# A change to a kernel

A Trainium2 kernel in raw Bass. Each change is traced through the code before it is run; then its result is given, and at the end why.

## The inputs

From the reference program:

~~~python
kernel_name = 'mk_vit_tower_d2_tok_img256_r4_7b4a01'
~~~

The reference program's inputs, by name, type and shape:

~~~text
x: float32 [64, 3, 224, 224]
L0_tok_W: float32 [64, 768]
L0_tok_b: float32 [64]
L0_attn_Wq: float32 [512, 64]
L0_attn_Wk: float32 [512, 64]
L0_attn_Wv: float32 [512, 64]
L0_attn_Wo: float32 [64, 512]
L0_ffn_Wg: float32 [64, 8]
L0_ffn_bg: float32 [8]
L0_ffn_bias: float32 [8]
L0_ffn_W1: float32 [8, 64, 128]
L0_ffn_b1: float32 [8, 128]
L0_ffn_W2: float32 [8, 128, 64]
L0_ffn_b2: float32 [8, 64]
L1_attn_q_weight: float32 [64, 64]
L1_ffn_Wr: float32 [64, 64]
L1_ffn_br: float32 [64]
L1_ffn_W1: float32 [64, 64, 128]
L1_ffn_b1: float32 [64, 128]
L1_ffn_W2: float32 [64, 128, 64]
L1_ffn_b2: float32 [64, 64]
~~~

## The kernel

This version passes the check below. Parts that the changes do not touch are left out, as marked.

~~~python
from contextlib import ExitStack
import concourse.bass as bass
from concourse import mybir
F32 = mybir.dt.float32
F16 = mybir.dt.float16
BF16 = mybir.dt.bfloat16
I32 = mybir.dt.int32
U32 = mybir.dt.uint32
ALU = mybir.AluOpType
ACT = mybir.ActivationFunctionType
AX = mybir.AxisListType.X
PATCH = 16
EPS = 1e-5
NEG = -1e30
B2ROW = 96
# ... lines 16 to 23 stand in the diff
    def wait(self):
        self.eng.wait_ge(self.sem, self.n * self.per + self.done)
    def end(self):
        assert self.done == self.per, (self.done, self.per)
def vit_tower(nc, x, tokW, tokb, Wq, Wk, Wv, WoT, Wg, bg, bias, W1, b1, b1T, W2, b2,
              qw, Wr, br, E1W, out):
    NIMG, CH, HH, WW = x.shape
    NH, NW = HH // PATCH, WW // PATCH
    L = NH * NW
    LB = L // 2
    NPAIR = NIMG // 2
    T = NIMG * L
    NBLK = T // LB
    E = tokb.shape[0]
    KR = CH * PATCH
    HEADS = Wq.shape[0] // E
    SUB = 2 * HEADS
    X0, HID = W1.shape[0], W1.shape[2]
# ... lines 42 to 46 left out
    ROW = E + 2
    FAR = 2.0 ** 20
    SC_V, SC_0, SC_R = 64.0, 256.0, 16.0
    assert E == 64 and LB <= 128 and HID == 128 and L % 2 == 0 and 2 * T < FAR and X1 * CAP < 2 ** 24
    with ExitStack() as ctx:
        def sb(name, shape, dt=F32):
            return ctx.enter_context(nc.sbuf_tensor(name, shape, dt))
        def sem(name):
            return ctx.enter_context(nc.semaphore(name))
        def bank(name):
            return ctx.enter_context(nc.psum_tensor(name, [128, 512], F32))
        ps_s = [bank("ps_s0"), bank("ps_s1")]
        ps_u, ps_t, ps_o, ps_e = bank("ps_u"), bank("ps_t"), bank("ps_o"), bank("ps_e")
# ... lines 60 to 66 stand in the diff
        before = sb("before", [128, 128], BF16)
        ones16 = sb("ones16", [128, 128], BF16)
# ... lines 69 to 71 left out
        ident16 = sb("ident16", [LB, LB], F16)
# ... lines 73 to 84 left out
        v16 = sb("v16", [128, HEADS * E], F16)
        wg16 = sb("wg16", [128, X0], F16)
        w116 = sb("w116", [128, X0 * HID], F16)
        qw16 = sb("qw16", [128, 128], F16)
        wr16 = sb("wr16", [128, X1], F16)
# ... lines 90 to 98 stand in the diff
        xin = sb("xin", [128, NH, WW])
        NA = 4
        h_a = sb("h_a", [128, L])
# ... lines 102 to 106 left out
        xh_a = sb("xh_a", [128, 2 * L], F16)
        xl_a = sb("xl_a", [128, 2 * L], F16)
        vt = sb("vt", [LB, 4, HEADS * E])
# ... lines 110 to 117 left out
        pt = [sb(f"pt{i}", [LB, 3 * LB]) for i in range(NA)]
        h_b = sb("h_b", [128, L])
# ... lines 120 to 132 left out
        eone = sb("eone", [LB, 4])
        gates = sb("gates", [LB, 4, 2])
# ... lines 135 to 142 stand in the diff
        th = [sb(f"th{i}", [LB, 2 * L]) for i in range(2)]
        colsum = sb("colsum", [128, 1])
        half = sb("half", [128, L])
        hres = sb("hres", [LB, NBLK, E])
        rows = sb("rows", [LB, 8, ROW])
# ... lines 148 to 153 left out
        posi = sb("posi", [LB, 8], U32)
# ... lines 155 to 172 left out
        CB = 8
# ... lines 174 to 176 left out
        w_qk, w_vo, w_rest, w_emb, w_misc = sem("w_qk"), sem("w_vo"), sem("w_rest"), sem("w_emb"), sem("w_misc")
        zeroed, consts, pool_c, emb_zero = sem("zeroed"), sem("consts"), sem("pool_c"), sem("emb_zero")
        g_mm, g_hi, g_lo, prep = sem("g_mm"), sem("g_hi"), sem("g_lo"), sem("prep")
        raw_free, bias_mm = sem("raw_free"), sem("bias_mm")
        x_in, emb_done, h_ready, hb_ready = sem("x_in"), sem("emb_done"), sem("h_ready"), sem("hb_ready")
        a_vs, a_rs, b_vs, b_rs = sem("a_vs"), sem("a_rs"), sem("b_vs"), sem("b_rs")
        a_rb, a_rbs, b_rb, b_rbs, pa_self, pb_self = sem("a_rb"), sem("a_rbs"), sem("b_rb"), sem("b_rbs"), sem("pa_self"), sem("pb_self")
        a_cen, a_sq, a_var, a_x, a_self = sem("a_cen"), sem("a_sq"), sem("a_var"), sem("a_x"), sem("a_self")
        v_mm, v_evac, u_mm, u_hi, u_lo = sem("v_mm"), sem("v_evac"), sem("u_mm"), sem("u_hi"), sem("u_lo")
# ... lines 186 to 193 stand in the diff
        cnt_mm, cum_in, cum_mm, past_in, meta_mm, meta_done, fill_out, d_self = sem("cnt_mm"), sem("cum_in"), sem("cum_mm"), sem("past_in"), sem("meta_mm"), sem("meta_done"), sem("fill_out"), sem("d_self")
        x_tile = [sem(f"x_tile{i}") for i in range(NB2)]
        xT_mm, xT_sb, zt_mm, hT_sb, yt_mm, yo_done = sem("xT_mm"), sem("xT_sb"), sem("zt_mm"), sem("hT_sb"), sem("yt_mm"), sem("yo_done")
        y_out = [sem(f"y_out{i}") for i in range(NB2)]
        y_in = [sem(f"y_in{i}") for i in range(2)]
        ys_done, fin_done = sem("ys_done"), sem("fin_done")
# ... lines 200 to 208 stand in the diff
        def x_rows(img):
            return x[img:img + 1] if isinstance(img, int) else x[bass.ds(img, 1)]
        @block.sync
        def _(sp):
            def load_images(n):
                for img in range(2):
                    for c in range(CH):
                        src = x_rows(2 * n + img)[:, c].rearrange("o (a p) w -> p (o a) w", p=PATCH)
                        r = 64 * img + c * PATCH
                        sp.dma_start(xin[r:r + PATCH], src).then_inc(x_in, 16)
# ... lines 219 to 229 left out
            for r in range(2):
                lo, hi = 64 * r, 64 * r + E
                sp.dma_start(raw2[lo:hi, 0:X0], Wg).then_inc(w_misc, 16)
                sp.dma_start(raw2[lo:hi, X0:X0 + X1], Wr).then_inc(w_misc, 16)
# ... lines 234 to 240 stand in the diff
            sp.dma_start(brb[:], br.partition_broadcast(LB)).then_inc(w_misc, 16)
            sp.wait_ge(g_mm, 2)
# ... lines 243 to 246 left out
                         WoT.rearrange("(h d) e -> d h e", d=E)).then_inc(w_vo, 16)
            sp.wait_ge(g_mm, 3)
# ... lines 249 to 279 stand in the diff
            FG = 16
            with sp.Fori(0, X1 // FG) as e:
                alone(sp)
# ... lines 283 to 288 left out
            def load_tiles(g, reuse):
                src = metai[0:1, g] if isinstance(g, int) else metai[0:1, bass.ds(g, 1)].rearrange("o g i k -> o (g i) k")
# ... lines 291 to 306 left out
            def load_y(s, i, reuse):
                if reuse:
                    sp.wait_ge(ys_done, s - 1)
                for c in range(2):
                    src = y_d[bass.ds(T * c + s * (CB * LB), CB * LB)].rearrange("(b p) e -> p b e", p=LB)
# ... lines 312 to 330 left out
        def _(pool):
# ... lines 332 to 334 left out
            def own(ins):
                ins.then_inc(pool_c, 1)
                made[0] += 1
                pool.wait_ge(pool_c, made[0])
            def diagonal(m, fill, base=0):
                n = m.shape[1]
                return pool.affine_select(out=m, in_=m, compare_op=ALU.not_equal, fill=fill, base=base,
                                          pattern=[[-1, n]], channel_multiplier=1)
            own(pool.memset(ident[:], 0.0))
            diagonal(ident[:], 1.0).then_inc(consts, 1)
            for img in range(2):
                own(pool.memset(center[img][:], 0.0))
                own(pool.memset(center[img][64 * img:64 * img + 64], -1.0 / E))
                for c in range(2):
                    part = center[img][64 * img:64 * img + 64, 64 * c:64 * c + 64]
# ... lines 350 to 353 left out
            pool.affine_select(out=before[:], in_=before[:], compare_op=ALU.is_gt, fill=0.0, base=0,
                               pattern=[[1, 128]], channel_multiplier=-1).then_inc(consts, 1)
            pool.memset(ones16[:], 1.0).then_inc(consts, 1)
            own(pool.memset(upto[:], 1.0))
            pool.affine_select(out=upto[:], in_=upto[:], compare_op=ALU.is_ge, fill=0.0, base=0,
                               pattern=[[1, X1]], channel_multiplier=-1).then_inc(consts, 1)
            pool.memset(onesf[:], 1.0).then_inc(consts, 1)
            pool.memset(ones_row[:], 1.0).then_inc(consts, 1)
            pool.memset(power[:], -0.5).then_inc(consts, 1)
# ... lines 363 to 368 stand in the diff
            pool.memset(tail[:, E + 1:E + 2], FAR).then_inc(consts, 1)
            pool.memset(seen[:], 0.0).then_inc(consts, 1)
            pool.memset(seen16[:], 0.0).then_inc(consts, 1)
            def pool_stage_a(n, k):
                pool.wait_ge(e1_done, SUB * n + k + 1)
                alone(pool)
                view = e1[k % NA][:].rearrange("p b m -> p (b m)")
# ... lines 376 to 387 stand in the diff
                P.add(pool.tensor_tensor(st[:], st[:], power[0:LB], ALU.pow))
                P.wait()
                alone(pool)
                P.add(pool.tensor_copy(sth[:, 0, :], st[:]))
                P.wait()
                pool.tensor_tensor(sth[:, 1, :], st[:], sth[:, 0, :], ALU.subtract).then_inc(done, 1)
            def rstd_a(n):
                pool.wait_ge(a_vs, n + 1)
                PA.start(n)
                rstd(PA, st_a, sth_a, a_rs)
            def rstd_b(n, r):
                pool.wait_ge(b_vs, 3 * n + r + 1)
# ... lines 400 to 422 stand in the diff
                pool.indirect_dma_start(out=y_d, out_offset=bass.IndirectOffsetOnAxis(ap=dst[i][:, 0:1], axis=0),
                                        in_=yo[i][:], in_offset=None, bounds_check=2 * T - 1, oob_is_err=False).then_inc(y_out[i], 16)
            with pool.Fori(0, NTILE // NB2) as g:
# ... lines 426 to 429 left out
        def _(pe):
# ... lines 431 to 440 left out
            for h in range(HEADS):
                last = mm(ps_u[:, E * h:E * h + E], wq[:, h], wo[:, h], start=True, stop=True)
# ... lines 443 to 449 stand in the diff
            pe.wait_ge(prep, PREP)
            pe.wait_ge(g_lo, 3)
            def embed(n, part):
                if part == 0:
# ... lines 454 to 459 stand in the diff
                              start=px == 0, stop=px == PATCH - 1)
                if part == 7:
                    last.then_inc(emb_done, 1)
# ... lines 463 to 475 left out
            def start_a(n, step):
                if step == 0:
                    pe.wait_ge(h_ready, n + 1)
                    if not (isinstance(n, int) and n == 0):
                        pe.wait_ge(e1_done, SUB * n)
                    else:
                        pe.wait_ge(g_lo, 3)
                    centered(ps_s[0], h_a[:]).then_inc(a_cen, 1)
                if step == 1:
                    pe.wait_ge(a_sq, n + 1)
                    variances(ps_s[1], sq_a).then_inc(a_var, 1)
                if step == 2:
# ... lines 488 to 500 stand in the diff
                mm(ps_u[:, 0:2 * L], g16[:, h, :], xl_a[:], start=False, stop=True).then_inc(u_mm, 1)
# ... lines 502 to 509 stand in the diff
                for b in range(2):
                    uu = u[:, img * L + LB * b:img * L + LB * b + LB]
                    mm(ps_s[k % 2][0:LB, L * b:L * b + L], uu, xh_a[:, sl], start=True, stop=False)
                    last = mm(ps_s[k % 2][0:LB, L * b:L * b + L], uu, xl_a[:, sl], start=False, stop=True)
# ... lines 514 to 520 stand in the diff
                last.then_inc(t_mm, 1)
# ... lines 522 to 531 stand in the diff
            def stage_b(n, j):
                X, Y = ps_b
                if j in (0, 22, 36):
                    r = {0: 0, 22: 1, 36: 2}[j]
# ... lines 536 to 542 stand in the diff
                        pe.wait_ge(h3_done, n + 1)
                    centered(X, h_b[:]).then_inc(b_cen, 1)
# ... lines 545 to 550 stand in the diff
                    spread(Y, sth_b).then_inc(b_rb, 1)
                if j == 5:
                    pe.wait_ge(b_x, 3 * n + 1)
                    for c in range(4):
                        mm(X[0:LB, X0 * c:X0 * c + X0], xh_b[:, LB * c:LB * c + LB], wg16[:], start=True, stop=False)
                        last = mm(X[0:LB, X0 * c:X0 * c + X0], xl_b[:, LB * c:LB * c + LB], wg16[:], start=False, stop=True)
                    last.then_inc(g0_mm, 1)
# ... lines 558 to 570 stand in the diff
                        pe.wait_ge(hid_done, X0 * n + e)
                        for img in range(2):
                            last = mm(Y[64 * img:64 * img + E, 0:L], w2s[:, e - 1, :], hid[(e - 1) % 2][:, img * L:img * L + L],
                                      start=False, stop=e == X0, skip_group_check=True)
                        last.then_inc(y_mm, 1)
# ... lines 576 to 585 left out
                if j in (31, 32):
                    img = j - 31
# ... lines 588 to 613 left out
                if j == 46:
                    pe.wait_ge(chosen_done, n + 1)
                    for c in range(4):
                        o = Y[0:LB, X1 * c:X1 * c + X1]
                        mm(o, ones16[0:LB, 0:LB], seen16[:], start=True, stop=False)
                        for d in range(c):
# ... lines 620 to 657 stand in the diff
                round_(t + 1, True, t, t + 2)
            round_(NPAIR - 1, True, NPAIR - 2, None)
            round_(NPAIR, False, NPAIR - 1, None)
            pe.wait_ge(rows_done, NPAIR)
# ... lines 662 to 703 left out
        def _(act):
            def copy(dest, src, scale=1.0):
                return act.activation(dest, src, ACT.Copy, scale=scale)
            for g in range(2):
                act.wait_ge(g_mm, g + 1)
                copy(g16[:, 4 * g:4 * g + 4, :].rearrange("p h i -> p (h i)"), ps_s[g][:], E ** -0.5).then_inc(g_hi, 1)
            act.wait_ge(g_mm, 3)
            copy(v16[:], ps_u[:], SC_V).then_inc(g_hi, 1)
            act.wait_ge(consts, CONSTS)
            act.wait_ge(w_emb, 64)
            def start_a(n, step):
# ... lines 715 to 721 stand in the diff
                if step == 1:
                    act.wait_ge(a_var, n + 1)
                    act.activation(st_a[:], ps_s[1][0:LB, 0:4], ACT.Identity, bias=eps[0:LB, 0:1]).then_inc(a_vs, 1)
                if step == 2:
# ... lines 726 to 734 stand in the diff
            def exp1(n, k):
                act.wait_ge(max_done, SUB * n + k + 1)
                if not (isinstance(n, int) and n == 0 and k < NA):
                    act.wait_ge(e2_done, SUB * n + k - NA + 1)
# ... lines 739 to 756 left out
            def stage_b(n, j):
                X, Y = ps_b
                if j in (0, 23, 37):
                    r = {0: 0, 23: 1, 37: 2}[j]
                    act.wait_ge(b_cen, 3 * n + r + 1)
                    act.activation(sq_b[:], X[:, 0:2 * L], ACT.Square).then_inc(b_sq, 1)
                if j in (1, 25, 39):
                    r = {1: 0, 25: 1, 39: 2}[j]
                    act.wait_ge(b_var, 3 * n + r + 1)
                    act.activation(st_b[:], Y[0:LB, 0:4], ACT.Identity, bias=eps[0:LB, 0:1]).then_inc(b_vs, 1)
                if j in (3, 27, 42):
                    act.wait_ge(b_rb, 3 * n + {3: 0, 27: 1, 42: 2}[j] + 1)
                    copy(rs_b[:], Y[:, 0:2 * L]).then_inc(b_rbs, 1)
                if j in (7, 46):
                    act.wait_ge(*((g0_dif, n + 1) if j == 7 else (g1_dif, n + 1)))
# ... lines 772 to 780 stand in the diff
                    act.wait_ge(x3_mm, n + 1)
                    copy(x3t[:].rearrange("p c e -> p (c e)"), Y[0:LB, 0:4 * E]).then_inc(x3_sb, 1)
                if j in (32, 33):
                    img = j - 32
                    act.wait_ge(s3_mm, 2 * n + img + 1)
                    act.activation(th[img][:], ps_b[img][0:LB, 0:2 * L], ACT.Tanh, scale=0.5).then_inc(th_done, 1)
                if j == 45:
                    act.wait_ge(h3T_mm, n + 1)
                    if not (isinstance(n, int) and n == 0):
                        act.wait_ge(rows_out, 16 * 8 * n)
                    src = X[0:LB, 256:512].rearrange("p (c e) -> p c e", e=E)
                    for choice in range(2):
                        copy(rows[:].rearrange("p (c o) r -> p c o r", o=2)[:, :, choice, 0:E], src)
                    dest = hres[:, 4 * n:4 * n + 4, :] if isinstance(n, int) else hres[:, bass.ds(4 * n, 4), :]
                    for img in range(2):
# ... lines 796 to 813 stand in the diff
                        if 0 <= k - 1 < SUB:
# ... lines 815 to 831 stand in the diff
                    act.wait_ge(yt_mm, t - 1)
# ... lines 833 to 839 left out
        @block.vector
# ... lines 841 to 857 stand in the diff
                ins.then_inc(d_self, 1)
                chain[0] += 1
                dve.wait_ge(d_self, chain[0])
# ... lines 861 to 878 left out
            own(last)
            own(dve.memset(xT[0][E:E + 1, :], 1.0))
# ... lines 881 to 886 stand in the diff
                    A.add(dve.tensor_tensor(xf_a[:], ps_s[0][:, 0:2 * L], rs_a[:], ALU.mult))
                    A.wait()
                    A.add(dve.tensor_copy(xh_a[:], xf_a[:]))
                    A.wait()
                    dve.tensor_tensor(xl_a[:], xf_a[:], xh_a[:], ALU.subtract).then_inc(a_x, 1)
            def u_lo_step(n, h):
                dve.wait_ge(u_hi, HEADS * n + h + 1)
                u = us[h % 2]
                dve.tensor_tensor(u[64:128], ps_u[64:128, 0:2 * L], u[64:128], ALU.subtract).then_inc(u_lo, 1)
# ... lines 896 to 902 left out
            def scale_step(n, k):
# ... lines 904 to 906 left out
                for b in range(2):
                    part = p2[k % NA][:, LB * b:LB * b + LB * (b + 1)]
# ... lines 909 to 933 left out
            def stage_b(n, j):
                X, Y = ps_b
# ... lines 936 to 951 left out
                if j == 8:
                    dve.wait_ge(g0_exp, n + 1)
                    gate_weights()
                    B.add(dve.tensor_tensor(weighed[:, :, 0:X0], onehot[:, :, 0:X0],
# ... lines 956 to 970 stand in the diff
                if j == 30:
                    dve.wait_ge(q_hi, n + 1)
                    dve.tensor_tensor(q16[64:128], X[64:128, 0:2 * L], q16[64:128], ALU.subtract).then_inc(q_lo, 1)
# ... lines 974 to 991 left out
                if j == 47:
# ... lines 993 to 1007 left out
                    B.wait()
                    B.add(dve.tensor_copy(posi[:], posf[:]))
                    B.add(dve.reduce_sum(added[:], chosen[:].rearrange("p c x -> p x c"), AX))
                    B.wait()
                    B.add(dve.tensor_tensor(seen[:], seen[:], added[:], ALU.add))
# ... lines 1013 to 1030 stand in the diff
                        if 0 <= k - 1 < SUB:
# ... lines 1032 to 1052 stand in the diff
            own(dve.tensor_scalar(less[:], steps[:], cnt[:, 0:1], None, ALU.is_lt))
            dve.reduce_sum(ntl[:], less[:], AX).then_inc(cum_in, 1)
            own(dve.tensor_tensor(fillf[:], ps_b[1][0:1, 0:X1], region[0:1, :], ALU.add))
# ... lines 1056 to 1105 left out
def kernel(**inputs):
# ... lines 1107 to 1111 left out
    E, K = i["L0_tok_W"].shape
    CH = i["x"].shape[1]
    X, _, HID = i["L1_ffn_W1"].shape
# ... lines 1115 to 1140 left out
~~~

## The check

Each version is built for the chip and then run in the instruction-level simulator with its race detector on. The run must end, and the outputs must be finite and agree with the reference within bounds. A version can fail by a data race, a semaphore race, a deadlock, NaN or inf, wrong values, a read of memory that it has not written, or a refusal by the build. The simulator fills memory that was never written with NaN and refuses most reads of bytes that still belong to an earlier tile.

## Change 1, to the kernel above

~~~diff
--- before.py
+++ after.py
@@ -16,8 +16,8 @@
 class Chain:
     def __init__(self, eng, sem, per_round):
         self.eng, self.sem, self.per, self.n, self.done = eng, sem, per_round, 0, 0
-    def start(self, n):
-        self.n, self.done = n, 0
+    def start(self, n, done=0):
+        self.n, self.done = n, done
     def add(self, instruction):
         instruction.then_inc(self.sem, 1)
         self.done += 1
@@ -60,7 +60,6 @@
         ps_b = [bank("ps_b0"), bank("ps_b1")]
         rows_d = nc.dram_tensor("rows_scratch", (X1 * CAP + TILE, ROW), F32).ap()
         y_d = nc.dram_tensor("y_scratch", (2 * T, E), F32).ap()
-        gate_d = nc.dram_tensor("gate_scratch", (NPAIR, X0, 2 * L), F32).ap()
         ident = sb("ident", [128, 128])
         center = [sb("center_a", [128, 128]), sb("center_b", [128, 128])]
         average = sb("average", [128, 128])
@@ -90,9 +89,9 @@
         w2s = sb("w2s", [HID, X0, E])
         b1raw = sb("b1raw", [HID, X0])
         nb1 = sb("nb1", [HID, X0])
-        b1diag = sb("b1diag", [HID, X0, X0])
-        b2raw = sb("b2raw", [X0, E])
-        b2p = sb("b2p", [X0, E])
+        b1diag = sb("b1diag", [HID, X0, 2 * X0])
+        b2raw = sb("b2raw", [2 * X0, E])
+        b2p = sb("b2p", [2 * X0, E])
         bgb = sb("bgb", [LB, 2, X0])
         brb = sb("brb", [LB, X1])
         tail = sb("tail", [TILE, ROW])
@@ -135,8 +134,11 @@
         onehot = sb("onehot", [LB, 8, X1])
         weighed = sb("weighed", [LB, 8, X1])
         comb = sb("comb", [LB, 4, X0])
-        combT = sb("combT", [X0, 2 * L])
-        combB = sb("combB", [128, X0, 2 * L])
+        comb16 = sb("comb16", [LB, 4, 2 * X0], F16)
+        combT = sb("combT", [2 * X0, 2 * L])
+        combT16 = sb("combT16", [2 * X0, 2 * L], F16)
+        pick = sb("pick", [2 * X0, X0, 128], F16)
+        gate = [sb(f"gate{i}", [HID, 2 * L]) for i in range(2)]
         hid = [sb(f"hid{i}", [HID, 2 * L]) for i in range(2)]
         q16 = sb("q16", [128, 2 * L], F16)
         x3t = sb("x3t", [LB, 4, E])
@@ -186,8 +188,8 @@
         s_mm, max_done, e1_done, mask_done, r1_done = sem("s_mm"), sem("max_done"), sem("e1_done"), sem("mask_done"), sem("r1_done")
         e2_done, p2_done, t_mm, t_evac, pv_mm = sem("e2_done"), sem("p2_done"), sem("t_mm"), sem("t_evac"), sem("pv_mm")
         b_cen, b_sq, b_var, b_x, b_self = sem("b_cen"), sem("b_sq"), sem("b_var"), sem("b_x"), sem("b_self")
-        g0_mm, g0_dif, g0_exp, comb_done, cT_mm, cT_sb = sem("g0_mm"), sem("g0_dif"), sem("g0_exp"), sem("comb_done"), sem("cT_mm"), sem("cT_sb")
-        cT_out, comb_in, z_mm, hid_done, y_mm, h2_done = sem("cT_out"), sem("comb_in"), sem("z_mm"), sem("hid_done"), sem("y_mm"), sem("h2_done")
+        g0_mm, g0_dif, g0_exp, comb_done, cT_mm, cT_sb, gate_mm, gate_sb = sem("g0_mm"), sem("g0_dif"), sem("g0_exp"), sem("comb_done"), sem("cT_mm"), sem("cT_sb"), sem("gate_mm"), sem("gate_sb")
+        z_mm, hid_done, y_mm, h2_done = sem("z_mm"), sem("hid_done"), sem("y_mm"), sem("h2_done")
         q_mm, q_hi, q_lo, x3_mm, x3_sb, s3_mm, th_done = sem("q_mm"), sem("q_hi"), sem("q_lo"), sem("x3_mm"), sem("x3_sb"), sem("s3_mm"), sem("th_done")
         val_mm, h3_done, h3T_mm, h3T_sb, g1_mm, g1_dif, g1_exp = sem("val_mm"), sem("h3_done"), sem("h3T_mm"), sem("h3T_sb"), sem("g1_mm"), sem("g1_dif"), sem("g1_exp")
         chosen_done, rank_mm, rows_done, rows_out = sem("chosen_done"), sem("rank_mm"), sem("rows_done"), sem("rows_out")
@@ -200,9 +202,12 @@
         fin_out = [sem(f"fin_out{i}") for i in range(2)]
         passed = {e: sem(f"passed_{n}") for e, n in ((mybir.EngineType.SP, "sp"), (mybir.EngineType.Pool, "pool"),
                                                      (mybir.EngineType.PE, "pe"), (mybir.EngineType.DVE, "dve"))}
-        A_LINKS, B_LINKS = 2 + SUB, 33
+        A_LINKS, B_LINKS = 2 + SUB, 35
+        PARTS = [(0, 1), (3, 4), (5, 6, 7), (8, 9, 10), (12, 13), (14, 15), (16, 17), (18, 19), (20, 21, 22), (23, 24, 25),
+                 (26, 27), (28, 29, 30), (31, 32), (33, 34, 35), (36, 37), (38, 39), (41, 42, 43), (44, 45), (46,), (47,)]
+        assert len(PARTS) == SUB + 4
         PREP = 11
-        CONSTS = 18
+        CONSTS = 19
         block = ctx.enter_context(nc.Block())
         def alone(eng):
             eng.sem_inc(passed[eng.engine], 1)
@@ -234,7 +239,8 @@
                 for c in range(2):
                     sp.dma_start(raw2[lo:hi, 128 + E * c:128 + E * (c + 1)], qw).then_inc(w_misc, 16)
             sp.dma_start(b1raw[:], b1T).then_inc(w_misc, 16)
-            sp.dma_start(b2raw[:], b2).then_inc(w_misc, 16)
+            for r in range(2):
+                sp.dma_start(b2raw[X0 * r:X0 * r + X0], b2).then_inc(w_misc, 16)
             sp.dma_start(w2s[:], W2.rearrange("x h e -> h x e")).then_inc(w_misc, 16)
             sp.dma_start(bgb[:, 0, :], bg.partition_broadcast(LB)).then_inc(w_misc, 16)
             sp.dma_start(bgb[:, 1, :], bias.partition_broadcast(LB)).then_inc(w_misc, 16)
@@ -249,31 +255,15 @@
             for r in range(2):
                 sp.dma_start(raw[64 * r:64 * r + E, 0:X0 * HID].rearrange("d (x h) -> d x h", x=X0),
                              W1.rearrange("x d h -> d x h")).then_inc(w_rest, 16)
-            def sp_stage_a(n, more=True):
-                if more:
-                    sp.wait_ge(emb_done, n + 2)
-                    load_images(n + 2)
-            def sp_stage_b(n):
-                sp.wait_ge(cT_sb, n + 1)
-                sp.dma_start(gate_d[n] if isinstance(n, int) else gate_d[bass.ds(n, 1)].rearrange("o x t -> (o x) t"),
-                             combT[:]).then_inc(cT_out, 16)
-                sp.wait_ge(cT_out, 16 * (n + 1))
-                alone(sp)
-                sp.wait_ge(hid_done, X0 * n) if not (isinstance(n, int) and n == 0) else None
-                src = gate_d[n] if isinstance(n, int) else gate_d[bass.ds(n, 1)].rearrange("o x t -> (o x) t")
-                sp.dma_start(combB[:].rearrange("p x t -> p (x t)"),
-                             src.rearrange("x t -> (x t)").partition_broadcast(128)).then_inc(comb_in, 16)
+            def sp_stage_a(n):
+                sp.wait_ge(emb_done, n + 2)
+                load_images(n + 2)
             sp.wait_ge(emb_done, 1)
             load_images(1)
             sp_stage_a(0)
-            sp_stage_b(0)
             sp_stage_a(1)
             with sp.Fori(1, NPAIR - 3) as t:
-                sp_stage_b(t)
                 sp_stage_a(t + 1)
-            sp_stage_b(NPAIR - 3)
-            sp_stage_b(NPAIR - 2)
-            sp_stage_b(NPAIR - 1)
             sp.wait_ge(rows_out, 16 * 8 * NPAIR)
             sp.wait_ge(meta_done, 1)
             sp.dma_start(rows_d[X1 * CAP:X1 * CAP + TILE], tail[:]).then_inc(fill_out, 16)
@@ -363,6 +353,11 @@
             pool.memset(eps[:], EPS).then_inc(consts, 1)
             own(pool.memset(ident16[:], 0.0))
             diagonal(ident16[:], 1.0).then_inc(consts, 1)
+            own(pool.memset(pick[:], 0.0))
+            for c in range(2):
+                own(pool.affine_select(out=pick[:], in_=pick[:], compare_op=ALU.not_equal, fill=1.0, base=-X0 * c,
+                                       pattern=[[-1, X0], [0, 128]], channel_multiplier=1))
+            pool.memset(eone[:], 0.0).then_inc(consts, 1)
             pool.iota(iota_i[:], pattern=[[1, NTILE]], base=0, channel_multiplier=0).then_inc(consts, 1)
             pool.iota(iota_p_i[:], pattern=[[0, 1]], base=0, channel_multiplier=1).then_inc(consts, 1)
             own(pool.memset(tail[:], 0.0))
@@ -376,12 +371,12 @@
                 diag = bass.AP(view.tensor, view.offset, [list(view.ap[0]), [3 * LB, 2], [1, LB]])
                 pool.affine_select(out=diag, in_=diag, compare_op=ALU.is_ge, fill=NEG, base=0,
                                    pattern=[[0, 2], [-1, LB]], channel_multiplier=1).then_inc(mask_done, 1)
-            def pool_stage_b(n):
-                pool.wait_ge(rows_done, n + 1)
-                alone(pool)
-                for c in range(8):
-                    pool.indirect_dma_start(out=rows_d, out_offset=bass.IndirectOffsetOnAxis(ap=posi[:, c:c + 1], axis=0),
-                                            in_=rows[:, c, :], in_offset=None).then_inc(rows_out, 16)
+            def scatter(n, c):
+                if c == 0:
+                    pool.wait_ge(rows_done, n + 1)
+                    alone(pool)
+                pool.indirect_dma_start(out=rows_d, out_offset=bass.IndirectOffsetOnAxis(ap=posi[:, c:c + 1], axis=0),
+                                        in_=rows[:, c, :], in_offset=None).then_inc(rows_out, 16)
             pool.wait_ge(consts, CONSTS)
             PA, PB = Chain(pool, pa_self, 2), Chain(pool, pb_self, 6)
             def rstd(P, st, sth, done):
@@ -400,23 +395,25 @@
                 if r == 0:
                     PB.start(n)
                 rstd(PB, st_b, sth_b, b_rs)
-            def round_(n, a, nb):
-                if a:
-                    rstd_a(n)
-                if nb is not None:
-                    rstd_b(nb, 0)
-                for k in range(SUB):
-                    if a:
+            def round_(n, a, nb, nr, nxt):
+                for k in range(SUB + 4):
+                    if a and k < SUB:
                         pool_stage_a(n, k)
-                    if nb is not None and k in (9, 14):
-                        rstd_b(nb, 1 if k == 9 else 2)
-                if nb is not None:
-                    pool_stage_b(nb)
-            round_(0, True, None)
-            round_(1, True, 0)
-            with pool.Fori(1, NPAIR - 1) as t:
-                round_(t + 1, True, t)
-            round_(NPAIR, False, NPAIR - 1)
+                    if nb is not None and k in (0, 9, 15):
+                        rstd_b(nb, (0, 9, 15).index(k))
+                    if nr is not None and 1 <= k <= 8:
+                        scatter(nr, k - 1)
+                    if nxt and k == SUB + 1:
+                        rstd_a(n + 1)
+            rstd_a(0)
+            round_(0, True, None, None, True)
+            round_(1, True, 0, None, True)
+            with pool.Fori(1, NPAIR - 2) as t:
+                round_(t + 1, True, t, t - 1, True)
+            round_(NPAIR - 1, True, NPAIR - 2, NPAIR - 3, False)
+            round_(NPAIR, False, NPAIR - 1, NPAIR - 2, False)
+            for c in range(8):
+                scatter(NPAIR - 1, c)
             def send(t, i):
                 pool.wait_ge(yo_done, t + 1)
                 alone(pool)
@@ -443,7 +440,7 @@
             last.then_inc(g_mm, 1)
             pe.wait_ge(prep, 3)
             for e in range(X0):
-                last = mm(ps_t[0:X0, 0:E], b1diag[:, e, :], w2s[:, e, :], start=e == 0, stop=e == X0 - 1)
+                last = mm(ps_t[0:2 * X0, 0:E], b1diag[:, e, :], w2s[:, e, :], start=e == 0, stop=e == X0 - 1)
             last.then_inc(bias_mm, 1)
             pe.wait_ge(consts, CONSTS)
             pe.wait_ge(w_emb, 64)
@@ -454,6 +451,8 @@
                     pe.wait_ge(x_in, 16 * 2 * CH * (n + 1))
                     if not (isinstance(n, int) and n == 0):
                         pe.wait_ge(h_ready, n)
+                    if not (isinstance(n, int) and n < 2):
+                        pe.wait_ge(gate_sb, X0 * (n - 1))
                 for px in range(2 * part, 2 * part + 2):
                     last = mm(ps_e[:, 0:L], tokw[0:64 + KR, px, :],
                               xin[0:64 + KR].rearrange("p a (b q) -> p a b q", q=PATCH)[:, :, :, px],
@@ -488,13 +487,19 @@
                     pe.wait_ge(a_rs, n + 1)
                     spread(ps_s[1], sth_a).then_inc(a_rb, 1)
                 if step == 3:
+                    u_step(n, 0)
+                    v_step(n, 0)
+                    s_step(n, 0)
+            def v_step(n, c):
+                if c == 0:
+                    pe.wait_ge(t_evac, SUB * n) if not (isinstance(n, int) and n == 0) else None
+                else:
+                    pe.wait_ge(v_evac, 4 * n + c)
+                mm(ps_t[0:LB, :], xh_a[:, LB * c:LB * c + LB], v16[:], start=True, stop=False)
+                mm(ps_t[0:LB, :], xl_a[:, LB * c:LB * c + LB], v16[:], start=False, stop=True).then_inc(v_mm, 1)
+            def u_step(n, h):
+                if h == 0:
                     pe.wait_ge(a_x, n + 1)
-                    for c in range(4):
-                        if c >= 2:
-                            pe.wait_ge(v_evac, 4 * n + c - 1)
-                        mm(ps_s[c % 2][0:LB, :], xh_a[:, LB * c:LB * c + LB], v16[:], start=True, stop=False)
-                        mm(ps_s[c % 2][0:LB, :], xl_a[:, LB * c:LB * c + LB], v16[:], start=False, stop=True).then_inc(v_mm, 1)
-            def u_step(n, h):
                 if not (isinstance(n, int) and n == 0 and h == 0):
                     pe.wait_ge(u_lo, HEADS * n + h)
                 mm(ps_u[:, 0:2 * L], g16[:, h, :], xh_a[:], start=True, stop=False)
@@ -502,8 +507,6 @@
             def s_step(n, k):
                 h, img = k // 2, k % 2
                 pe.wait_ge(u_lo, HEADS * n + h + 1)
-                if k == 0:
-                    pe.wait_ge(v_evac, 4 * n + 4)
                 if k >= 2:
                     pe.wait_ge(e1_done, SUB * n + k - 1)
                 u, sl = us[h % 2], slice(img * L, img * L + L)
@@ -514,7 +517,9 @@
                 last.then_inc(s_mm, 1)
             def t_step(n, k):
                 pe.wait_ge(p2_done, SUB * n + k + 1)
-                if not (isinstance(n, int) and n == 0 and k == 0):
+                if k == 0:
+                    pe.wait_ge(v_evac, 4 * n + 4)
+                else:
                     pe.wait_ge(t_evac, SUB * n + k)
                 for c in range(3):
                     last = pe.transpose(ps_t[0:LB, LB * c:LB * c + LB], p2[k % NA][:, LB * c:LB * c + LB], ident[0:LB, 0:LB])
@@ -522,10 +527,12 @@
             def pv_step(n, k):
                 h, img = k // 2, k % 2
                 pe.wait_ge(t_evac, SUB * n + k + 1)
-                if k == 0 and not (isinstance(n, int) and n == 0):
-                    pe.wait_ge(hb_ready, n)
+                if k == 0:
+                    if not (isinstance(n, int) and n == 0):
+                        pe.wait_ge(hb_ready, n)
+                    mm(ps_o[:, 0:L], ident[:], h_a[:], start=True, stop=False, skip_group_check=True)
                 o = ps_o[64 * img:64 * img + E]
-                mm(o[:, 0:L], vt[:, 2 * img, E * h:E * h + E], pt[k % NA][:, 0:L], start=h == 0, stop=False,
+                mm(o[:, 0:L], vt[:, 2 * img, E * h:E * h + E], pt[k % NA][:, 0:L], start=False, stop=False,
                    skip_group_check=True)
                 mm(o[:, LB:L], vt[:, 2 * img + 1, E * h:E * h + E], pt[k % NA][:, L:L + LB], start=False,
                    stop=h == HEADS - 1, skip_group_check=True).then_inc(pv_mm, 1)
@@ -536,7 +543,7 @@
                     if r == 0:
                         pe.wait_ge(hb_ready, n + 1)
                         if not (isinstance(n, int) and n == 0):
-                            pe.wait_ge(rows_done, n)
+                            pe.wait_ge(h3T_sb, n)
                     elif r == 1:
                         pe.wait_ge(h2_done, n + 1)
                     else:
@@ -545,6 +552,8 @@
                 if j in (1, 24, 38):
                     r = {1: 0, 24: 1, 38: 2}[j]
                     pe.wait_ge(b_sq, 3 * n + r + 1)
+                    if r == 0 and not (isinstance(n, int) and n == 0):
+                        pe.wait_ge(rows_done, n)
                     variances(Y, sq_b).then_inc(b_var, 1)
                 if j in (3, 26, 41):
                     pe.wait_ge(b_rs, 3 * n + {3: 0, 26: 1, 41: 2}[j] + 1)
@@ -558,13 +567,19 @@
                 if j == 9:
                     pe.wait_ge(comb_done, n + 1)
                     for c in range(4):
-                        last = pe.transpose(Y[0:X0, LB * c:LB * c + LB], comb[:, c, :], ident[0:LB, 0:LB])
+                        last = mm(Y[0:2 * X0, LB * c:LB * c + LB], comb16[:, c, :], ident16[:], start=True, stop=True)
                     last.then_inc(cT_mm, 1)
                 if j == 12:
                     pe.wait_ge(cT_sb, n + 1)
                     for img in range(2):
                         mm(Y[64 * img:64 * img + E, 0:L], b2p[:], combT[:, img * L:img * L + L], start=True, stop=False,
                            skip_group_check=True)
+                if 12 <= j < 12 + X0:
+                    e = j - 12
+                    pe.wait_ge(cT_sb, n + 1)
+                    if e >= 1:
+                        pe.wait_ge(gate_sb, X0 * n + e)
+                    mm(ps_e[:, 0:2 * L], pick[:, e, :], combT16[:], start=True, stop=True).then_inc(gate_mm, 1)
                 if 13 <= j <= 13 + X0:
                     e = j - 13
                     if e >= 1:
@@ -620,38 +635,33 @@
                             mm(o, ones16[0:LB, 0:LB], chosen[:, d, :], start=False, stop=False)
                         last = mm(o, before[0:LB, 0:LB], chosen[:, c, :], start=False, stop=True)
                     last.then_inc(rank_mm, 1)
-            def round_(n, a, b, e):
-                nb = b
-                j = 0
-                for step in range(4):
-                    if a:
-                        start_a(n, step)
-                    if nb is not None:
-                        stage_b(nb, j)
-                        stage_b(nb, j + 1)
-                    j += 2
-                if a:
-                    u_step(n, 0)
-                    s_step(n, 0)
-                for k in range(SUB + 4):
+            def round_(n, a, nb, e):
+                for k, js in enumerate(PARTS):
                     if a:
                         if k + 1 < SUB:
                             s_step(n, k + 1)
                         if k % 2 == 0 and k // 2 + 1 < HEADS:
                             u_step(n, k // 2 + 1)
+                        if k < 3:
+                            v_step(n, k + 1)
                     if nb is not None:
-                        stage_b(nb, j)
+                        stage_b(nb, js[0])
                     if a and 0 <= k - 3 < SUB:
                         t_step(n, k - 3)
-                    if e is not None and k < 8:
-                        embed(e, k)
+                    if e is not None and 9 <= k < SUB:
+                        for part in ((k - 9,) if k < SUB - 1 else (6, 7)):
+                            embed(e, part)
                     if nb is not None:
-                        stage_b(nb, j + 1)
+                        for j in js[1:]:
+                            stage_b(nb, j)
                     if a and 0 <= k - 4 < SUB:
                         pv_step(n, k - 4)
-                    j += 2
+                    if e is not None and k >= SUB:
+                        start_a(n + 1, k - SUB)
             for part in range(8):
                 embed(0, part)
+            for step in range(4):
+                start_a(0, step)
             round_(0, True, None, 1)
             round_(1, True, 0, 2)
             with pe.Fori(1, NPAIR - 2) as t:
@@ -715,7 +725,7 @@
                 if step == 0:
                     act.wait_ge(emb_done, n + 1)
                     if not (isinstance(n, int) and n == 0):
-                        act.wait_ge(hb_ready, n)
+                        act.wait_ge(pv_mm, SUB * n - (SUB - 1))
                     act.activation(h_a[:], ps_e[:, 0:L], ACT.Identity, bias=tokbias[:, 0:1]).then_inc(h_ready, 1)
                     act.wait_ge(a_cen, n + 1)
                     act.activation(sq_a[:], ps_s[0][:, 0:2 * L], ACT.Square).then_inc(a_sq, 1)
@@ -726,9 +736,13 @@
                     act.wait_ge(a_rb, n + 1)
                     copy(rs_a[:], ps_s[1][:, 0:2 * L]).then_inc(a_rbs, 1)
                 if step == 3:
-                    for c in range(4):
-                        act.wait_ge(v_mm, 4 * n + c + 1)
-                        copy(vt[:, c, :], ps_s[c % 2][0:LB, :], 1.0 / SC_V).then_inc(v_evac, 1)
+                    u_hi_step(n, 0)
+                    v_out(n, 0)
+            def v_out(n, c):
+                act.wait_ge(v_mm, 4 * n + c + 1)
+                if c == 0 and not (isinstance(n, int) and n == 0):
+                    act.wait_ge(pv_mm, SUB * n)
+                copy(vt[:, c, :], ps_t[0:LB, :], 1.0 / SC_V).then_inc(v_evac, 1)
             def u_hi_step(n, h):
                 act.wait_ge(u_mm, HEADS * n + h + 1)
                 copy(us[h % 2][:], ps_u[:, 0:2 * L]).then_inc(u_hi, 1)
@@ -772,9 +786,14 @@
                     act.activation(edif[:], dif[:], ACT.Exp).then_inc(g0_exp if j == 7 else g1_exp, 1)
                 if j == 10:
                     act.wait_ge(cT_mm, n + 1)
-                    if not (isinstance(n, int) and n == 0):
-                        act.wait_ge(cT_out, 16 * n)
-                    copy(combT[:], Y[0:X0, 0:2 * L]).then_inc(cT_sb, 1)
+                    copy(combT16[:], Y[0:2 * X0, 0:2 * L])
+                    copy(combT[:], Y[0:2 * X0, 0:2 * L]).then_inc(cT_sb, 1)
+                if 12 <= j < 12 + X0:
+                    e = j - 12
+                    act.wait_ge(gate_mm, X0 * n + e + 1)
+                    if e >= 2:
+                        act.wait_ge(hid_done, X0 * n + e - 1)
+                    copy(gate[e % 2][:], ps_e[:, 0:2 * L]).then_inc(gate_sb, 1)
                 if j == 30:
                     act.wait_ge(q_mm, n + 1)
                     copy(q16[:], X[:, 0:2 * L]).then_inc(q_hi, 1)
@@ -796,18 +815,8 @@
                         d2 = hres[:, 4 * n + 2 * img:4 * n + 2 * img + 2, :] if isinstance(n, int) else hres[:, bass.ds(4 * n + 2 * img, 2), :]
                         last = copy(d2, X[0:LB, 0:256].rearrange("p (b i e) -> p i b e", b=2, i=2)[:, img])
                     last.then_inc(h3T_sb, 1)
-            def round_(n, a, nb):
-                j = 0
-                for step in range(4):
-                    if a:
-                        start_a(n, step)
-                    if nb is not None:
-                        stage_b(nb, j)
-                        stage_b(nb, j + 1)
-                    j += 2
-                if a:
-                    u_hi_step(n, 0)
-                for k in range(SUB + 4):
+            def round_(n, a, nb, nxt):
+                for k, js in enumerate(PARTS):
                     if a:
                         if k < SUB:
                             exp1(n, k)
@@ -815,17 +824,26 @@
                             exp2(n, k - 1)
                         if k % 2 == 0 and k // 2 + 1 < HEADS:
                             u_hi_step(n, k // 2 + 1)
+                        if k < 3:
+                            v_out(n, k + 1)
                     if nb is not None:
-                        stage_b(nb, j)
-                        stage_b(nb, j + 1)
+                        for j in js:
+                            stage_b(nb, j)
                     if a and 0 <= k - 3 < SUB:
                         t_out(n, k - 3)
-                    j += 2
-            round_(0, True, None)
-            round_(1, True, 0)
-            with act.Fori(1, NPAIR - 1) as t:
-                round_(t + 1, True, t)
-            round_(NPAIR, False, NPAIR - 1)
+                    if nxt and k >= SUB:
+                        start_a(n + 1, k - SUB)
+                if a:
+                    act.wait_ge(pv_mm, SUB * (n + 1))
+                    copy(h_b[:], ps_o[:, 0:L]).then_inc(hb_ready, 1)
+            for step in range(4):
+                start_a(0, step)
+            round_(0, True, None, True)
+            round_(1, True, 0, True)
+            with act.Fori(1, NPAIR - 2) as t:
+                round_(t + 1, True, t, True)
+            round_(NPAIR - 1, True, NPAIR - 2, False)
+            round_(NPAIR, False, NPAIR - 1, False)
             def h_out(t, i):
                 act.wait_ge(zt_mm, t + 1)
                 if not (isinstance(t, int) and t < 2):
@@ -841,17 +859,19 @@
         def _(dve):
             dve.wait_ge(consts, CONSTS)
             dve.tensor_copy(iota[:], iota_i[:]).then_inc(prep, 1)
-            dve.wait_ge(w_misc, 16 * 14)
+            dve.wait_ge(w_misc, 16 * 15)
             dve.tensor_copy(iota_p[:], iota_p_i[:]).then_inc(prep, 1)
             for e in range(X0):
-                last = dve.tensor_scalar(b1diag[:, e, :], ident[:, 0:X0], 0.0, None, ALU.mult)
+                last = dve.tensor_scalar(b1diag[:, e, :], ident[:, 0:2 * X0], 0.0, None, ALU.mult)
             last.then_inc(d_self, 1)
             dve.wait_ge(d_self, 1)
-            dve.tensor_copy(b1diag[:].rearrange("p a b -> p (a b)")[:, 0:X0 * X0:X0 + 1], b1raw[:]).then_inc(prep, 1)
+            for c in range(2):
+                last = dve.tensor_copy(b1diag[:].rearrange("p a b -> p (a b)")[:, X0 * c:X0 * c + (X0 - 1) * (2 * X0 + 1) + 1:2 * X0 + 1], b1raw[:])
+            last.then_inc(prep, 1)
             dve.wait_ge(bias_mm, 1)
             dve.tensor_scalar(w2s[:].rearrange("p x e -> p (x e)"), w2s[:].rearrange("p x e -> p (x e)"), 1.0 / SC_0, None, ALU.mult).then_inc(prep, 1)
             dve.tensor_scalar(nb1[:], b1raw[:], -SC_0, None, ALU.mult).then_inc(prep, 1)
-            dve.tensor_tensor(b2p[:], ps_t[0:X0, 0:E], b2raw[:], ALU.add).then_inc(prep, 1)
+            dve.tensor_tensor(b2p[:], ps_t[0:2 * X0, 0:E], b2raw[:], ALU.add).then_inc(prep, 1)
             dve.tensor_tensor(bgb[:, 0, :], bgb[:, 0, :], bgb[:, 1, :], ALU.add).then_inc(prep, 1)
             chain = [1]
             def own(ins):
@@ -881,6 +901,8 @@
             own(dve.memset(xT[1][E:E + 1, :], 1.0))
             A, B = Chain(dve, a_self, A_LINKS), Chain(dve, b_self, B_LINKS)
             def start_a(n, step):
+                if step == 3:
+                    u_lo_step(n, 0)
                 if step == 2:
                     A.start(n)
                     dve.wait_ge(a_rbs, n + 1)
@@ -956,15 +978,18 @@
                                             gates[:].rearrange("p c o -> p (c o)").unsqueeze(2).to_broadcast([LB, 8, X0]), ALU.mult))
                     B.wait()
                     w = weighed[:].rearrange("p (c o) x -> p c o x", o=2)
-                    dve.tensor_tensor(comb[:], w[:, :, 0, 0:X0], w[:, :, 1, 0:X0], ALU.add).then_inc(comb_done, 1)
+                    B.add(dve.tensor_tensor(comb[:], w[:, :, 0, 0:X0], w[:, :, 1, 0:X0], ALU.add))
+                    B.wait()
+                    B.add(dve.tensor_copy(comb16[:, :, 0:X0], comb[:]))
+                    B.wait()
+                    dve.tensor_tensor(comb16[:, :, X0:2 * X0], comb[:], comb16[:, :, 0:X0], ALU.subtract).then_inc(comb_done, 1)
                 if 13 <= j < 13 + X0:
                     e = j - 13
                     dve.wait_ge(z_mm, X0 * n + e + 1)
-                    if e == 0:
-                        dve.wait_ge(comb_in, 16 * (n + 1))
+                    dve.wait_ge(gate_sb, X0 * n + e + 1)
                     if e >= 2:
                         dve.wait_ge(y_mm, X0 * n + e - 1)
-                    dve.scalar_tensor_tensor(hid[e % 2][:], X[:, 0:2 * L], nb1[:, e:e + 1], combB[:, e, :], ALU.max, ALU.mult).then_inc(hid_done, 1)
+                    dve.scalar_tensor_tensor(hid[e % 2][:], X[:, 0:2 * L], nb1[:, e:e + 1], gate[e % 2][:], ALU.max, ALU.mult).then_inc(hid_done, 1)
                 if j == 21:
                     dve.wait_ge(y_mm, X0 * n + X0)
                     dve.tensor_tensor(h_b[:], Y[:, 0:L], h_b[:], ALU.add).then_inc(h2_done, 1)
@@ -1013,18 +1038,9 @@
                     B.wait()
                     dve.tensor_copy(seen16[:], seen[:]).then_inc(rows_done, 1)
                     B.end()
-            def round_(n, a, nb):
-                j = 0
-                for step in range(4):
-                    if a:
-                        start_a(n, step)
-                    if nb is not None:
-                        stage_b(nb, j)
-                        stage_b(nb, j + 1)
-                    j += 2
-                if a:
-                    u_lo_step(n, 0)
-                for k in range(SUB + 4):
+            def round_(n, a, nb, nxt):
+                A.start(n, 2)
+                for k, js in enumerate(PARTS):
                     if a:
                         if k < SUB:
                             max_step(n, k)
@@ -1032,21 +1048,23 @@
                             r1_step(n, k - 1)
                         if 0 <= k - 2 < SUB:
                             scale_step(n, k - 2)
+                            if k - 2 == SUB - 1:
+                                A.end()
                         if k % 2 == 0 and k // 2 + 1 < HEADS:
                             u_lo_step(n, k // 2 + 1)
                     if nb is not None:
-                        stage_b(nb, j)
-                        stage_b(nb, j + 1)
-                    j += 2
-                if a:
-                    A.end()
-                    dve.wait_ge(pv_mm, SUB * (n + 1))
-                    dve.tensor_tensor(h_b[:], ps_o[:, 0:L], h_a[:], ALU.add).then_inc(hb_ready, 1)
-            round_(0, True, None)
-            round_(1, True, 0)
-            with dve.Fori(1, NPAIR - 1) as t:
-                round_(t + 1, True, t)
-            round_(NPAIR, False, NPAIR - 1)
+                        for j in js:
+                            stage_b(nb, j)
+                    if nxt and k >= SUB:
+                        start_a(n + 1, k - SUB)
+            for step in range(4):
+                start_a(0, step)
+            round_(0, True, None, True)
+            round_(1, True, 0, True)
+            with dve.Fori(1, NPAIR - 2) as t:
+                round_(t + 1, True, t, True)
+            round_(NPAIR - 1, True, NPAIR - 2, False)
+            round_(NPAIR, False, NPAIR - 1, False)
             dve.wait_ge(cnt_mm, 1)
             own(dve.tensor_copy(cnt[:], ps_b[0][0:X1, 0:1]))
             own(dve.tensor_scalar(steps[:], iota[0:X1, 0:T // TILE + 1], float(TILE), None, ALU.mult))
~~~

### Trace

1. Hunks in order.
- `Chain.start` takes `done`. `gate_d` goes.
- `b1diag`, `b2raw`, `b2p` and `combT` double to 2*X0 rows or columns. `combB` goes; `comb16`, `combT16`, `pick` and `gate[2]` come.
- Semaphores `gate_mm`, `gate_sb` replace `cT_out`, `comb_in`. B_LINKS 33 to 35, CONSTS 18 to 19, and PARTS is new.
- SP loads b2 twice and loses `sp_stage_b`.
- Pool builds `pick`, sets `eone`, spreads the scatters and moves `rstd_a`.
- PE: V moves from ps_s to ps_t, gates go through ps_e, the residual goes through `ident` into ps_o, and `start_a(n+1)` runs inside round n.
- ACT: `v_out`, gate copies, `h_b` copy. DVE: `comb16`, gate read, new rounds.

2. Counts. w_misc: 8 in the r loop, b1raw, two b2raw, w2s, two bgb and brb make 15; DVE waits `16 * 15`. consts gains exactly the `eone` memset; the `pick` writes use `own`. B gains two adds (`comb`, the `comb16` high part), so 35. prep keeps one increment for the two diagonal copies, so PREP 11 holds.

3. Shapes. `e == X0` falls at j=21, where DVE waits for all of y_mm, so X0=8. The use of image 224 with PATCH 16 gives L=196, LB=98, 2L=392. The b1diag slice starts at 8c, with step 17 and end 8c+120: 8 elements, at e*16+e+8c. `pick` has p-x-8c=0 filled with 1, so row x and row 8+x feed expert x. The high and low halves sum to `comb`. b2p repeats the bias in rows 8 to 15, so b2p times combT gives the bias once. All new matmuls have fp16 or fp32 pairs. ps_e[:, 0:392] lies in one 2 KiB bank. The DVE gate op reads one PSUM input, X. SBUF: combB alone frees 12.25 KiB, more than the additions.

4. ps_e sharing. Gates run at j=12..19, k=4..7; embed at k=9..15. Round 1 embeds 2 and waits `gate_sb, X0 * (n - 1)` = 8, the gates of nb=0. In the loop, e=t+2 waits for 8(t+1), the gates of nb=t. Can a gate overwrite unread embedding? PE passed `h_ready` in `start_a` at k=16 of the round before. Between gates, `gate_sb, X0*n+e` orders ACT's read before the next write.

5. `gate[e % 2]`. ACT at e=2 waits hid_done 8n+1, which is the DVE read of gate[0]. For e=0 of the next pair, gate_mm comes after PE's wait for hid_done 8n+8. DVE waits gate_sb 8n+e+1. No cycle: PE j=14 needs gate_sb 8n+2, ACT at j=13 gives it without hid_done.

6. comb16, combT, combT16. DVE rewrites comb16 after g0_exp of the next pair, hence after PE's next g0_mm, which follows the old transposes. TensorE matmuls complete in program order, as the Trainium skill's TensorE page says. ACT rewrites combT after cT_mm, later than the old j=12..19 readers. The same-engine comb read has `B.wait()` before both uses, as the VectorE page's warning about same-engine read-after-write demands.

7. V through ps_t. `v_step(n,0)` waits t_evac 16n; the last t_out is k=18 and this runs at k=19. c=1..3 wait v_evac 4n+c, c=3 at k=2. `t_step(n,0)` at k=3 waits v_evac 4n+4. vt is overwritten only after `pv_mm, SUB * n`; PE issues pv 15 before `start_a` step 3 in k=19. At n=0, ps_t was read for b2p, and PE waits PREP.

8. ps_s. `s_step(n,0)` writes bank 0 after a_x, which follows DVE's read of it. `s_step(n,1)` writes bank 1; ACT's rs_a copy gave a_rbs before DVE's a_x. Dropping the v_evac wait is covered. Step 0 of the next pair waits e1_done 16(n+1), given at k=15.

9. h_a and ps_o. pv k=0 reads h_a with start=True over 128 partitions, and all later writes use start=False. That adds onto set bits. ACT overwrites h_a at k=16 after pv_mm 16(n+1)-15 = 16n+1, precisely pv 0. The hb_ready wait guards ps_o. ACT overwrites h_b at round end; its j=37 wait for b_cen and j=45 wait for h3T_mm put the printed and transpose reads first.

10. Chain A. `start_a(0)` adds 2, the round starts at 2, scale k=15 at k=17 reaches A_LINKS and `A.end()` passes; `start_a(n+1, 2)` at k=18 starts anew. PB: three rstd calls of two make 6; PA two.

11. Round ranges. Fori(1, NPAIR-2) ends with round NPAIR-2, which starts NPAIR-1; the tail rounds follow on all engines. Pool scatters 0 from round 2, NPAIR-3 in round NPAIR-1, NPAIR-2 in round NPAIR, NPAIR-1 after. ACT at j=45 waits 128*nb, satisfied by scatters up to nb-1, issued at k=1..8 of that round. No later scatter can feed this wait, since it needs rows_done nb+1.

12. Progress within k=16..19. PE k=18 waits chosen_done at j=46 before it issues `start_a` step 2; DVE k=18 waits a_rbs from that step before it reaches j=47. If DVE raised chosen_done only inside j=47, this would be a cycle. The lines that raise it are left out. Printed consumers sit at or after their producer's j (comb_done 8 to 9, cT_sb 10 to 12), so j of 46 or less is likely, but this stays unseen. Pool's rstd_b at k=0, 9, 15 matches ACT j=1, 25, 39; rstd_a at k=17 matches ACT step 1.

13. X and Y at the next pair. X is written at j=0 after h3T_sb n; PE has also passed chosen_done, so gating reads are over. Y, holding the ranks, is written at j=1 after rows_done n. Skipped j=2, 11, 40 have no printed work; left-out branches cannot be checked.

14. SP. The loads go 1, 2, 3, then t+3 up to NPAIR-1, each after emb_done; `cT_out` and `comb_in` have no remaining printed waiter.

15. Weighing: no printed line yields a fault. The riskiest new access is the gate write into ps_e, closed by `gate_sb, X0 * (n - 1)` and `h_ready`. The remaining doubt is step 12's possible cycle in left-out lines. The forecast is a pass.

Verdict before the run: it passes the check (chance of passing: 77 in 100).

### Result

The version passed the check.

## Why change 1 passed

A near version failed with a data race:

~~~text
RaceCondition: Single-core race (core 0)
READ(rin20) without proper synchronization with prior op WRITE(rin20) which is DVE instruction #461, but this READ is only synchronized with DVE instructions through #457.
Prior Instruction I-5711 : DVE Reciprocal wait:S[e2_done]>=R[DVE_tmp_5672] out=[dt.float32@rin20_set:[[2, 98], [1, 2]]] in=[dt.float32@sum20_set:[[2, 98], [1, 2]]]  update:S[a_self]++1
[cut]
~~~

From that version to this one:

~~~diff
--- before.py
+++ after.py
@@ -17,6 +17,6 @@
     def __init__(self, eng, sem, per_round):
         self.eng, self.sem, self.per, self.n, self.done = eng, sem, per_round, 0, 0
-    def start(self, n):
-        self.n, self.done = n, 0
+    def start(self, n, done=0):
+        self.n, self.done = n, done
     def add(self, instruction):
         instruction.then_inc(self.sem, 1)
@@ -1040,4 +1040,5 @@
                     B.end()
             def round_(n, a, nb, nxt):
+                A.start(n, 2)
                 for k, js in enumerate(PARTS):
                     if a:
~~~

The easiest place to break is the DVE chain `A`. `start_a(n + 1, 2)` now runs at k=18 of round n, so its `A.start(n)` and two `A.add` calls belong to the next pair, whose links finish one round later. `Chain` is Python state, and `wait()` builds `self.n * self.per + self.done` when the instruction is emitted. The body of `dve.Fori(1, NPAIR - 2)` is evidently emitted once.

Before the body, `round_(1, True, 0, True)` leaves `A.n` at 2. Round t+1 needs base t+1. `A.start(n, 2)` at the head of `round_` gives that base and keeps the two links already counted; `A_LINKS` is 2 + 16 = 18.

The near version differs only in lacking that call and the `done` argument. Its early waits in the body would use base 2: right at t=1, too low by 18 per trip from t=2 (not run separately). The message shows a read of `rin20` synchronized only through DVE instruction #457, while the Reciprocal that wrote it is #461 and increments `a_self`. Likely that read is the scaling step, most of whose lines are left out.

The deciding rule comes from the code and the message. The Trainium skill's VectorE page adds that DRAIN does not make a same-engine read-after-write safe.

On a chip. No chip run of this version is shown, and a pass in the simulator leaves that open.

The trace in hindsight. The forecast was right. Step 10 came nearest: "the round starts at 2" gives the right link count, 2 + 16 = 18. It checked `done` but not `n`; it never asked which base the loop body's waits would carry from the Python object, which is the near version's fault. Step 15 instead named the `ps_e` gate write as the riskiest access.

Step 12 rested on left-out lines for where `chosen_done` is raised; the pass settles that this checked version does not deadlock there. Step 13's doubt about left-out work at the skipped j values 2, 11 and 40 is settled only so far as the check's outcome goes.

To carry over. When a change moves the start of a Python-held wait counter into the previous round of a loop emitted once, check both the base and the count that the body's first waits capture, on the second trip and after the loop, and not only the links per round.
